# A change to a kernel

A Trainium2 kernel in raw Bass. Each change is traced through the code before it is run; then its result is given, and at the end why.

## The inputs

The reference program's inputs, by name, type and shape:

~~~text
x: float32 [6250, 256]
src: int32 [100000]
dst: int32 [100000]
edge_attr_20: float32 [100000, 20]
L0_gnn_Wf1: float32 [20, 256]
L0_gnn_bf1: float32 [256]
L0_gnn_Wf2: float32 [256, 256]
L0_gnn_bf2: float32 [256]
L0_gnn_Wu1: float32 [256, 256]
L0_gnn_bu1: float32 [256]
L0_gnn_Wu2: float32 [256, 256]
L0_gnn_bu2: float32 [256]
L0_gnn_gamma: float32 [256]
L0_gnn_beta: float32 [256]
L0_mix_Wqkv: float32 [256, 768]
L0_mix_Wproj: float32 [256, 256]
L0_mix_bproj: float32 [256]
L0_mix_ln_g: float32 [256]
L0_mix_ln_b: float32 [256]
L0_mix_Wg1: float32 [256, 64]
L0_mix_bg1: float32 [64]
L0_mix_Wg2: float32 [64, 256]
L0_mix_bg2: float32 [256]
L0_ffn_W_fx: float32 [256, 512]
L0_ffn_b_fx: float32 [512]
L0_ffn_W_x: float32 [256, 512]
L0_ffn_b_x: float32 [512]
L0_ffn_W_slice: float32 [64, 64]
L0_ffn_b_slice: float32 [64]
L0_ffn_W_q: float32 [64, 64]
L0_ffn_W_k: float32 [64, 64]
L0_ffn_W_v: float32 [64, 64]
L0_ffn_W_out: float32 [512, 256]
L0_ffn_b_out: float32 [256]
L0_ffn_temperature: float32 [1, 8, 1, 1]
~~~

## The kernel

This version passes the check below. Parts that the changes do not touch are left out, as marked.

~~~python
from contextlib import ExitStack
import concourse.bass as bass
from concourse import mybir
from concourse.alu_op_type import AluOpType as ALU
# ... lines 5 to 10 stand in the diff
P = 128
NODES, C = 6250, 256
CB = C // P
NT = -(-NODES // P)
TAIL = NODES - (NT - 1) * P
NPAD = NT * P
GT = 7
NG = NT // GT
GC = GT * P
HC = GC // 2
EDGES, EF = 100000, 20
ET = 8
EC = ET * P
NCH = 2 * -(-EDGES // (2 * EC))
EPAD = NCH * EC
TRASH = NODES
PAD_SRC = NODES + P
# ... lines 28 to 34 stand in the diff
HALF = P // 2
MH, MD = 8, 32
GH = C // 4
FH, FD, FG = 8, 64, 64
HG = FH * FG
HGB = HG // P
EPS = 1e-5
BIAS_ROWS = P
LOW_ROW = 32
XW = C + 2
# ... lines 45 to 48 left out
def split_rows(dram, t0, n):
    return dram[ds(t0 * P, n * P), :].rearrange("(t p) c -> p t c", p=P)
# ... lines 51 to 58 left out
def combine_moments(nc, dve, m, t0, n, step, base):
    half = lambda k: m.raw[:, ds(t0, n), k]
    cut = lambda b: b[:, ds(t0, n)]
    s, d, q = (m.tmp[:, k, ds(t0, n)] for k in range(3))
    nc.vector.tensor_tensor(s, half(1), half(4), ALU.add).then_inc(step, 1)
    nc.vector.tensor_tensor(d, half(1), half(4), ALU.subtract).then_inc(step, 1)
    nc.vector.tensor_tensor(q, half(2), half(5), ALU.add).then_inc(step, 1)
    dve.wait_ge(step, base + 3)
    nc.vector.tensor_scalar(cut(m.mean), s, 0.5, None, ALU.mult).then_inc(step, 1)
    nc.vector.scalar_tensor_tensor(out=d, in0=d, scalar=0.25, in1=d, op0=ALU.mult,
                                   op1=ALU.mult).then_inc(step, 1)
    nc.vector.tensor_scalar(q, q, 1.0 / C, EPS, ALU.mult, ALU.add).then_inc(step, 1)
# ... lines 71 to 76 stand in the diff
    for n in range(CLEARS):
        eng.dma_start(flat[:, n * width:(n + 1) * width], g.zeros).then_inc(g.table_clear[k], 16)
def first_layernorm(nc, sem, sb, g):
    parts = [(PART * k, PART) for k in range(4)] + [(NT - 1, 1)]
    x = sb("x_rows_a", [P, NT, C], F32)
    xn = sb("xn_a", [P, NT, C], F32)
    halves = [sb(f"xn_halves{k}", [P, PART, 2, C], F32R) for k in range(2)]
    ones_f = sb("ones_f", [BIAS_ROWS, P], F32)
    x_in = [sem(f"x_in{k}") for k in range(len(parts))]
    tail_clear = sem("a_tail_clear")
# ... lines 87 to 90 left out
    rstd_ready = sem("a_rstd_ready")
    xn_ready = sem("a_xn_ready")
    xn_out = sem("a_xn_out")
    high_ready = sem("a_high_ready")
    low_ready = sem("a_low_ready")
    halves_out = [sem(f"a_halves_out{k}") for k in range(2)]
    zero_ready = sem("a_zero_ready")
    filled = sem("a_filled")
    ones_filled = sem("a_ones_filled")
    weights_in = sem("a_weights_in")
# ... lines 101 to 106 stand in the diff
        @block.sync
        def _(sp):
            for k, (t0, n) in enumerate(parts[:-1]):
                sp.dma_start(x[:, t0:t0 + n, :], split_rows(g.x_dram, t0, n)).then_inc(x_in[k], 16)
            sp.wait_ge(tail_clear, 1)
            sp.dma_start(x[0:TAIL, NT - 1, :], g.x_dram[(NT - 1) * P:NODES, :]).then_inc(x_in[last], 16)
            for k, (t0, n) in enumerate(parts):
                sp.wait_ge(xn_ready, t0 + n)
                sp.dma_start(split_rows(g.xn_dram, t0, n), xn[:, t0:t0 + n, :]).then_inc(xn_out, 16)
                sp.wait_ge(high_ready, k + 1)
# ... lines 117 to 121 left out
            for k in range(2):
                sp.wait_ge(halves_out[k], 16 * len(parts[k::2]))
        @block.gpsimd
        def _(pool):
            nc.gpsimd.memset(g.zeros, 0.0).then_inc(zero_ready, 1)
            nc.gpsimd.memset(g.ident[:], 0.0).then_inc(filled, 1)
            nc.gpsimd.memset(g.earlier[:], 1.0).then_inc(filled, 1)
            pool.wait_ge(filled, 2)
            nc.gpsimd.affine_select(out=g.ident[:], in_=g.ident[:], compare_op=ALU.not_equal, fill=1.0,
                                    base=0, pattern=[[-1, P]], channel_multiplier=1)
# ... lines 132 to 143 stand in the diff
            act.wait_ge(bias_clear, len(g.biases))
# ... lines 145 to 150 stand in the diff
                if k >= 2:
                    act.wait_ge(halves_out[k % 2], 16 * (k // 2))
                nc.scalar.activation(halves[k % 2][:, 0:n, 0, :], xn[:, t0:t0 + n, :], ACT.Copy).then_inc(high_ready, 1)
            for k in range(len(parts)):
                t0, n = parts[k]
                act.wait_ge(var_ready, k + 1)
                nc.scalar.activation(m.rstd[:, t0:t0 + n], m.rstd[:, t0:t0 + n], ACT.Sqrt).then_inc(std_ready, 1)
                if k:
# ... lines 159 to 164 stand in the diff
            for whole, _, _ in g.biases:
                nc.vector.memset(whole[:], 0.0).then_inc(bias_clear, 1)
            nc.vector.memset(ones_f[:], 1.0).then_inc(ones_filled, 1)
            dve.wait_ge(ones_filled, 1)
            nc.vector.tensor_copy(g.ones2[:], ones_f[:])
            def gather_stats(k):
                t0, n = parts[k]
                dve.wait_ge(x_in[k], 16)
                for t in range(t0, t0 + n):
                    nc.vector.bn_stats(m.raw[:, t, :], x[:, t, :]).then_inc(stats, 1)
# ... lines 175 to 192 left out
            for k, (whole, halves, _) in enumerate(g.biases):
# ... lines 194 to 242 left out
T_OUT_PER, K_OUT_PER = 8, 10
SLOTS = 16
EXP_SLOTS = (1, 2, 5, 6)
GRAM_SLOT = 7
PASS_CHUNKS = (4, 4, 6)
PASS_START = (0, 2 * NG, 4 * NG)
assert 7 * NG == NCH // 2
def is_first(v):
    return isinstance(v, int) and v == 0
def is_known(v, value):
    return isinstance(v, int) and v == value
def pair_tiles(k):
# ... lines 255 to 279 stand in the diff
    msg_high = sb("msg_high", [P, 2, 2, C], F32R)
    msg_low = sb("msg_low", [P, 2, 2, C], F32R)
    same = sb("same", [P, 2, ET, P], F32R)
    rank = sb("rank", [P, ET], F32)
    rank_scr = sb("rank_scr", [P, ET, P], mybir.dt.bfloat16)
    redirect = sb("redirect", [P, ET], F32)
    summed = [sb(f"summed{p}", [P, ET, C], F32) for p in range(2)]
    setup = [s[:].rearrange("p t c -> p (t c)") for s in summed]
    src_i = setup[0][:, 0:NCH * ET].bitcast(I32)
    dst_w = setup[0][:, NCH * ET:2 * NCH * ET]
    ends_all = setup[1][:, 0:2 * NW].rearrange("p (k n) -> p k n", k=2)
    extremes = sb("extremes", [NCH, 2, PAIRS], F32)
# ... lines 292 to 302 left out
    row_in = [sem(f"e_row_in{p}") for p in range(2)]
# ... lines 304 to 310 left out
    drow_in = [sem(f"e_drow_in{h}") for h in range(2)]
# ... lines 312 to 323 left out
    out_ready = sem("e_out_ready")
    sum_made = sem("e_sum_made")
    sum_ready = sem("e_sum_ready")
    added = [sem(f"e_added{k}") for k in range(TABLES)]
    xn = sb("xn_stage", [P, GT, C], F32)
    res = sb("res_stage", [P, GT, C], F32)
# ... lines 330 to 355 left out
    def along(eng, chunk, scores=None, gram=None, output=None):
        def group(k, s, share):
# ... lines 358 to 361 left out
            for n in range(PASS_CHUNKS[k]):
                i = PASS_START[k] + PASS_CHUNKS[k] // 2 * s + n // 2
                chunk(i, n % 2, is_known(i, NCH // 2 - 1) and n % 2 == 1,
# ... lines 365 to 367 left out
            with eng.Fori(1, NG - 1) as s:
                group(k, s, share)
            group(k, NG - 1, share)
        groups(0, scores)
        groups(1, gram)
        groups(2, output)
    with nc.Block() as block:
        @block.sync
        def _(sp):
# ... lines 377 to 390 stand in the diff
            def chunk(i, p, last, work):
                c = 2 * i + p
                goes_on = not is_known(i, NCH // 2 - 1)
                for j in range(PAIRS):
                    if j == 0:
                        if goes_on:
                            sp.wait_ge(same_ready, PAIRS * (c + 1))
                            load_src(c + 2, p)
                        if not last:
# ... lines 400 to 414 left out
            def scores(s, slot):
                if slot == 12 and not is_known(s, NG - 1):
                    sp.wait_ge(t_made, T_SCORES + 4 * s + 4)
                    sp.wait_ge(stats, GT * s + GT)
                    load_stage(s + 1)
            def gram(s, slot):
                if slot == 0:
                    if is_first(s):
                        sp.wait_ge(t_made, T_SCORES + 4 * NG)
                        sp.wait_ge(stats, NT)
                    else:
                        sp.wait_ge(gram_made, 1 + GT * s)
                    load_stage(s)
            def store_res(s):
                sp.wait_ge(res_ready, 4 * s + 4)
                sp.dma_start(split_rows(g.res_dram, s * GT, GT), res[:]).then_inc(res_out, 16)
            def load_x(s):
                if not is_first(s):
                    sp.wait_ge(res_out, 16 * s)
                if is_known(s, NG - 1):
                    sp.dma_start(res[:, 0:GT - 1, :], split_rows(g.x_dram, s * GT, GT - 1)).then_inc(x_in, 16)
                    sp.dma_start(res[0:TAIL, GT - 1, :], g.x_dram[(NT - 1) * P:NODES, :]).then_inc(x_in, 16)
                else:
                    sp.dma_start(res[:], split_rows(g.x_dram, s * GT, GT)).then_inc(x_in, 16)
            def output(s, slot):
                if slot == 0 and is_first(s):
                    sp.wait_ge(gram_made, 1 + NT)
                    load_stage(0)
                if slot == 4:
                    if not is_first(s):
# ... lines 445 to 470 left out
        def _(pool):
            def gather(c, j):
                pool.wait_ge(gath_copied, PAIRS * c + j + 1)
                for t in range(2):
                    n = ET * c + 2 * j + t
                    nc.gpsimd.indirect_dma_start(
                        gathered[:, j, t, :], None, g.xn_dram,
                        bass.IndirectOffsetOnAxis(ap=dst_all[:, n:n + 1], axis=0)).then_inc(late_in[j], 16)
            def scatter(c, j):
                if j == 0:
# ... lines 481 to 493 stand in the diff
            is_wide = pool.value_load(wide_i[0:1, 0:1], min_val=0, max_val=1)
            with pool.If(is_wide > 0):
                gather(0, 0)
                gather(0, 1)
                for c in range(NCH):
                    for j in range(PAIRS):
                        n = PAIRS * c + j + 2
                        if n < NW:
                            gather(n // PAIRS, n % PAIRS)
                        scatter(c, j)
            with pool.Else():
                for j in range(PAIRS):
                    pool.sem_inc(late_in[j], 32 * NCH)
                for c in range(NCH):
# ... lines 508 to 514 stand in the diff
            def hidden(c, h, f):
                pe.wait_ge(attr_ready, 2 * c + h + 1)
                if not (is_first(c) and h == 0 and f == 0):
                    pe.wait_ge(hid_ready, 4 * c + 2 * h + f)
                T.matmul(hps[:], wf1_parts[:, ds(f * P, P)], attr_parts[:, h, :],
                         start=True, stop=True).then_inc(hid_made, 1)
            def gather(c, j):
                pe.wait_ge(spread_ready, PAIRS * c + j + 1)
                pe.wait_ge(window_in[j], 16 * (c + 1))
                if not (is_first(c) and j == 0):
# ... lines 525 to 529 left out
            def filt(c, j):
                pe.wait_ge(hid_ready, 4 * c + (2 if j < 2 else 4))
                if not (is_first(c) and j < 2):
# ... lines 533 to 540 left out
            def merge(c, p, j):
                pe.wait_ge(low_ready, PAIRS * c + j + 1)
                pe.wait_ge(same_ready, PAIRS * c + j + 1)
                if not (is_first(c) and j == 0):
                    pe.wait_ge(sum_ready, PAIRS * c + j)
                for t in range(2):
                    for k, half in enumerate((msg_high, msg_low)):
# ... lines 548 to 550 left out
            def chunk(i, p, last, work):
                c = 2 * i + p
                for j in range(PAIRS):
# ... lines 554 to 564 left out
                    elif not is_first(c):
                        merge(c - 1, 1 - p, PAIRS - 1)
                    work(j)
            def turn_rows(out, rows, n_tiles):
                for t in range(n_tiles):
                    for b in range(CB):
                        mm = T.transpose(out[:, ds((t * CB + b) * P, P)], rows[:, t, ds(b * P, P)], g.ident[:])
# ... lines 572 to 596 left out
            def gram(s, slot):
# ... lines 598 to 601 left out
                if GRAM_SLOT <= slot < GRAM_SLOT + GT:
                    t = slot - GRAM_SLOT
                    pe.wait_ge(k_free, 1 + K_GRAM + 4 * s + 4)
                    pe.wait_ge(t_free, 1 + T_GRAM + GT * s + t)
                    rows = rows_of(s * GT + t)
                    for f in range(CB):
                        mm = T.transpose(bankT[0:rows, ds(f * P, P)], turnedT[:, f, ds(t * P, rows)], g.ident[:])
                    mm.then_inc(t_made, 1)
                if GRAM_SLOT < slot <= GRAM_SLOT + GT:
# ... lines 611 to 613 left out
                    pe.wait_ge(node_ready, GT * s + t + 1)
                    rows = rows_of(s * GT + t)
                    for b in range(CB):
                        mm = T.matmul(bankG[:, ds(b * C, C)], xn[0:rows, t, ds(b * P, P)], e_node[0:rows, t % 2, :],
                                      start=is_first(s) and t == 0 and b == 0,
                                      stop=is_known(s, NG - 1) and t == GT - 1 and b == CB - 1,
# ... lines 620 to 637 left out
            def output(s, slot):
                t0, k0 = T_OUT + T_OUT_PER * s, K_OUT + K_OUT_PER * s
                if is_first(s) and slot == 0:
                    context()
                if is_first(s) and slot == 1:
# ... lines 643 to 670 left out
                if slot >= 12:
# ... lines 672 to 674 left out
                    for n, t in enumerate(pair_tiles(k)):
# ... lines 676 to 683 left out
            for t in range(ET):
                mm = T.transpose((bankT, bankK)[t // 4][0:NCH, ds(t % 4 * P, P)],
                                 dst_w.rearrange("p (c t) -> p t c", t=ET)[:, t, :], g.ident[:])
# ... lines 687 to 691 left out
            along(pe, chunk, scores, gram, output)
            merge(NCH - 1, 1, PAIRS - 1)
        @block.scalar
        def _(act):
            A = nc.scalar
            def silu(c, h, f):
                act.wait_ge(hid_made, 4 * c + 2 * h + f + 1)
                if not is_first(c):
                    act.wait_ge(filt_made, PAIRS * (c - 1) + 2 * h + 2)
                A.activation(hidT[:, h, f, :], hps[:], ACT.Silu, bias=g.bf1[:, f:f + 1]).then_inc(hid_ready, 1)
# ... lines 702 to 709 stand in the diff
                act.wait_ge(attr_in[h], 48 * (c + 1))
                if not is_first(c):
                    act.wait_ge(hid_made, 4 * (c - 1) + 2 * h + 2)
                A.activation(attr_parts[:, h, :], attr[:, h, :], ACT.Copy).then_inc(attr_rounded, 1)
            def high_half(c, j):
                act.wait_ge(msg_ready, PAIRS * c + j + 1)
                A.activation(msg_high[:, j % 2, :, :], msg[:, j % 2, :, :], ACT.Copy).then_inc(high_ready, 1)
            def copy_rows(c, j):
                act.wait_ge(gath_made, PAIRS * c + j + 1)
                if not is_first(c):
# ... lines 720 to 722 left out
            def chunk(i, p, last, work):
                c = 2 * i + p
                for j in range(PAIRS):
# ... lines 726 to 738 left out
                    elif not is_first(c):
# ... lines 740 to 752 left out
            def gram(s, slot):
                if slot in EXP_SLOTS:
# ... lines 755 to 757 left out
                    if is_first(s):
                        act.wait_ge(maxed, CB)
                    act.wait_ge(k_made, K_GRAM + 4 * s + j + 1)
                    act.wait_ge(t_made, T_GRAM + GT * s)
# ... lines 762 to 778 left out
                    act.wait_ge(k_made, k0 + 2 + j + 1)
                    A.activation(gate[:, f, ds(h * HC, HC)], bankK[:, 0:HC], ACT.Sigmoid,
                                 bias=g.bg2[:, f:f + 1]).then_inc(k_free, 1)
            act.wait_ge(win_step, WIN_ENDS)
            with nc.allow_non_contiguous_dma(reason="four hundred numbers"):
                act.dma_start(g.ends_dram.rearrange("k (c t) -> c k t", t=PAIRS), extremes[:]).then_inc(ends_out, 16)
            act.wait_ge(ends_out, 16)
            act.dma_start(ends_all.rearrange("p k n -> p (k n)"),
                         g.ends_dram.rearrange("(a k) n -> a (k n)", a=1).to_broadcast([P, 2 * NW])).then_inc(ends_in, 16)
            for h in range(2):
# ... lines 789 to 797 stand in the diff
        def _(dve):
            V = nc.vector
            def low_attr(c, h):
                dve.wait_ge(attr_rounded, 2 * c + h + 1)
                V.tensor_tensor(attr_parts[64:SPAN, h, :], attr[64:SPAN, h, :],
                                attr_parts[64:SPAN, h, :].bitcast(F32), ALU.subtract).then_inc(attr_ready, 1)
            def indicate(c, j):
                if j % 2 == 0:
                    dve.wait_ge(drow_in[j // 2], 16 * (c + 1))
                if not (is_first(c) and j < 2):
                    dve.wait_ge(gath_made, PAIRS * c + j - 1)
                V.tensor_scalar(spread[:, j % 2, :], dst_row[:, j // 2, ds(j % 2 * PC, PC)],
# ... lines 810 to 815 left out
            def equal(i, p, t):
                c = 2 * i + p
                if t == 0:
                    dve.wait_ge(row_in[p], 16 * i + 16)
                    if not is_first(i):
                        dve.wait_ge(sum_made, PAIRS * (c - 1))
                row = src_row[:, p, ds(t * P, P)]
                col = src_f[:, ds(c * ET + t, 1)]
                V.tensor_scalar(same[:, p, t, :], row, col, None, ALU.is_equal)
                op = V.scalar_tensor_tensor(out=rank_scr[:, t, :], in0=row, scalar=col, in1=g.earlier[:],
                                            op0=ALU.is_equal, op1=ALU.mult, accum_out=rank[:, t:t + 1])
                if t % 2:
                    op.then_inc(same_ready, 1)
            def out_rows(i, p):
                c = 2 * i + p
                dve.wait_ge(same_ready, PAIRS * c + PAIRS)
# ... lines 832 to 841 stand in the diff
                dve.wait_ge(late_in[j], 32 * (c + 1))
                dve.wait_ge(filt_made, PAIRS * c + j + 1)
                if not (is_first(c) and j < 2):
                    dve.wait_ge(sum_made, PAIRS * c + j - 1)
                V.tensor_tensor(msg[:, j % 2, :, :], fps[j % 2][:].rearrange("p (t c) -> p t c", c=C),
                                gathered[:, j, :, :], ALU.mult).then_inc(msg_ready, 1)
            def chunk(i, p, last, work):
                c = 2 * i + p
                for j in range(PAIRS):
                    message(i, p, j)
# ... lines 852 to 865 left out
            def scores(s, slot):
                if slot < 4:
                    if slot == 0:
                        dve.wait_ge(stage_in, 16 * (s + 1))
                    for t in pair_tiles(slot):
                        V.bn_stats(m.raw[:, s * GT + t, :], xn[:, t, :]).then_inc(stats, 1)
# ... lines 872 to 884 left out
                if slot == 10:
                    dve.wait_ge(k_made, K_FOLD + 1)
                    V.tensor_tensor(g.bg1f[:], bankK[0:GH, 0:1], g.bg1[:], ALU.add).then_inc(k_free, 1)
# ... lines 888 to 900 left out
            def gram(s, slot):
                if is_first(s) and slot == 0:
                    dve.wait_ge(std_ready, 1)
                if GRAM_SLOT <= slot < GRAM_SLOT + GT:
                    t = slot - GRAM_SLOT
                    rows = rows_of(s * GT + t)
                    dve.wait_ge(t_made, T_GRAM + GT * s + t + 1)
                    dve.wait_ge(gram_made, 1 + GT * s + max(t - 1, 0))
                    V.tensor_copy(e_node[0:rows, t % 2, :], bankT[0:rows, 0:C]).then_inc(node_ready, 1)
                    dve.wait_ge(node_ready, GT * s + t + 1)
                    dve.sem_inc(t_free, 1)
            def context():
# ... lines 913 to 917 left out
                V.tensor_reduce(g.k_tot[:], g.k_sum[:], X, ALU.add).then_inc(stage, 1)
# ... lines 919 to 933 left out
            def output(s, slot):
                t0, k0 = T_OUT + T_OUT_PER * s, K_OUT + K_OUT_PER * s
                if is_first(s) and slot == 0:
                    context()
                if is_first(s) and slot == 1:
                    queries()
                if slot < 4:
                    if slot == 0:
                        dve.wait_ge(stage_in, 16 * (2 * NG + s + 1))
                    before = t0 + slot - 1 if slot >= 2 else t0 - T_OUT_PER + slot + 3
                    dve.wait_ge(t_made, before)
                    for n, t in enumerate(pair_tiles(slot)):
                        op = V.tensor_scalar(xhat[:, slot % 2, n, :], xn[:, t, :], m.mean[:, ds(s * GT + t, 1)],
                                             m.rstd[:, ds(s * GT + t, 1)], ALU.subtract, ALU.mult)
                    op.then_inc(xhat_ready, 1)
                if 4 <= slot < 8:
# ... lines 950 to 954 left out
                    V.tensor_tensor(res[:, here, :], res[:, here, :], xn[:, here, :], ALU.add).then_inc(presum_ready, 1)
# ... lines 956 to 962 left out
                if slot >= 12:
# ... lines 964 to 968 left out
                    V.tensor_tensor(res[:, here, :], bankK[:, 0:len(tiles) * C].rearrange("p (t c) -> p t c", c=C),
                                    res[:, here, :], ALU.add).then_inc(res_ready, 1)
# ... lines 971 to 977 left out
            V.tensor_reduce(half_f[:], g.earlier[:].rearrange("p (e k) -> p e k", k=2)[:, :, 1], X, ALU.add)
            V.tensor_copy(src_f[:], src_i).then_inc(cols_ready, 1)
            V.tensor_copy(trash_f[:], g.trash_i[:]).then_inc(cols_ready, 1)
            dve.wait_ge(cols_ready, 2)
            V.tensor_scalar(to_trash[:], src_f[:], trash_f[:, 0:1], -1.0, ALU.subtract, ALU.mult).then_inc(cols_ready, 1)
            dve.wait_ge(cols_ready, 3)
            dve.wait_ge(win_turned, 1)
            for k, bank in enumerate((bankT, bankK)):
                turned = bank[0:NCH, :].rearrange("c (t e) -> c t e", e=PC)
# ... lines 987 to 1003 left out
            V.tensor_scalar(window_row[:], ends_all[:, 0, :], half_f[:, 0:1], None, ALU.add).then_inc(win_step, 1)
# ... lines 1005 to 1008 left out
            for t in range(ET):
# ... lines 1010 to 1012 left out
def update_nodes(nc, sem, sb, g):
# ... lines 1014 to 1030 left out
    parts_in = [sem(f"u_parts_in{p}") for p in range(2)]
    weights = update_weights(sb, g)
    weights_in = sem("u_weights_in")
    res_in = sem("u_res_in")
    agg_ready = sem("u_agg_ready")
    turned = sem("u_turned")
    turn_copied = sem("u_turn_copied")
    hid_made = sem("u_hid_made")
    hid_ready = sem("u_hid_ready")
    h_made = sem("u_h_made")
    h_ready = sem("u_h_ready")
    stats = sem("u_stats")
    chain = sem("u_chain")
# ... lines 1044 to 1050 stand in the diff
    wu1h, wu1l = sb("wu1h", [P, CB, C], F32R), sb("wu1l", [P, CB, C], F32R)
    wu2h, wu2l = sb("wu2h", [P, CB, C], F32R), sb("wu2l", [P, CB, C], F32R)
    wu_high, wu_low = sem("u_wu_high"), sem("u_wu_low")
    turn_low = sem("u_turn_low")
    hid_rounded, hid_lowered = sem("u_hid_rounded"), sem("u_hid_lowered")
    hT = sb("hT", [P, CB, NPAD], F32)
    raw = sb("bn_raw", [P, CB, 2 * NG, 6], F32)
    mv = sb("bn_mv", [P, CB, 2], F32)
    sd = sb("bn_sd", [P, CB], F32)
    scale = sb("bn_scale", [P, CB], F32)
    shift = sb("bn_shift", [P, CB], F32)
    flat = [part[p][0][:].rearrange("p t c -> p (t c)") for p in range(2)]
    w_logit = flat[0][:, 0:CB * HG].rearrange("p (b n) -> p b n", b=CB)
    spread = flat[1][0:BIAS_ROWS, 0:HG]
    turn = [g.ps[0], g.ps[1]]
    ups = [g.ps[2], g.ps[3]]
    hps = [g.ps[4], g.ps[5]]
    bps = [g.ps[6], g.ps[7]]
    FOLD_BIAS = 7
    heads = lambda ap: ap.rearrange("p (h n) -> p h n", h=FH)
    wide = lambda ap, n: ap.unsqueeze(2).to_broadcast([n, FH, FG])
    with nc.Block() as block:
        @block.sync
# ... lines 1074 to 1084 stand in the diff
                pe.wait_ge(agg_ready, s + 1)
                for k in pairs:
                    if 4 * s + k >= 2:
                        pe.wait_ge(turn_low, 4 * s + k - 1)
                    for t in range(2 * k, min(2 * k + 2, GT)):
                        for b in range(CB):
                            mm = nc.tensor.transpose(turn[k % 2][:, ds((t % 2 * CB + b) * P, P)],
                                                     part[s % 2][0][:, t, ds(b * P, P)], g.ident[:])
                    mm.then_inc(turned, 1)
            def product(s, h, wh, wl, high, low, bank, made, ready):
                for f in range(CB):
# ... lines 1096 to 1098 left out
                    for b in range(CB):
                        for k, (x, y) in enumerate(((wh, high), (wh, low), (wl, high))):
# ... lines 1101 to 1127 left out
            for s in range(NG):
                pe.wait_ge(norm_ready, CB * (s + 1))
                for k in range(4):
                    if 4 * s + k >= 2:
                        pe.wait_ge(back_ready, 4 * s + k - 1)
                    for t in range(2 * k, min(2 * k + 2, GT)):
# ... lines 1134 to 1138 left out
        def _(act):
            with nc.allow_non_contiguous_dma(reason="bias columns: a few hundred elements"):
# ... lines 1141 to 1146 left out
                act.dma_start(temp[:], w["ffn_temperature"].rearrange("a h b c -> (a b c) h").to_broadcast([P, FH]))\
# ... lines 1148 to 1176 left out
                    copy_sums(s + 1)
            act.wait_ge(chain, 3)
            nc.scalar.activation(sd[:], sd[:], ACT.Sqrt).then_inc(chain, 1)
            act.wait_ge(chain, 8)
            for s in range(NG):
                for f in range(CB):
                    cols = hT[:, f, ds(s * GC, GC)]
                    nc.scalar.activation(cols, cols, ACT.Identity, bias=shift[:, f:f + 1],
                                         scale=scale[:, f:f + 1]).then_inc(norm_ready, 1)
            act.wait_ge(step, MOMENT_STEPS)
# ... lines 1187 to 1193 stand in the diff
                    nc.gpsimd.tensor_tensor(hid_low[:, j % CB, cols], hidT[s % 2][:, j % CB, cols],
                                            hid_high[:, j % CB, cols].bitcast(F32),
                                            ALU.subtract).then_inc(hid_lowered, 1)
        @block.vector
        def _(dve):
            def low_sums(s):
                for k in range(4):
                    n = 2 if k < 3 else 1
                    dve.wait_ge(turn_copied, 4 * s + k + 1)
                    cols = ds(k * 2 * P, n * P)
# ... lines 1204 to 1208 left out
            def fold_slices():
                dve.wait_ge(fold, 5)
                dve.wait_ge(folded, 1)
                nc.vector.tensor_tensor(heads(bias[:]), heads(g.ps[2][0:1, :]),
                                        b_slice[:].unsqueeze(1).to_broadcast([1, FH, FG]), ALU.add).then_inc(fold, 1)
# ... lines 1214 to 1219 left out
                dve.wait_ge(logit_w, CB)
                nc.vector.tensor_copy(g.logit_high[:], w_logit).then_inc(logit_w, 1)
                dve.wait_ge(logit_w, CB + 1)
                nc.vector.tensor_tensor(g.logit_low[:], w_logit, g.logit_high[:].bitcast(F32), ALU.subtract)
                dve.wait_ge(folded, 2)
                nc.vector.tensor_copy(spread, g.ps[3][0:BIAS_ROWS, :]).then_inc(fold, 1)
                dve.wait_ge(fold, 8)
                nc.vector.tensor_copy(g.logit_bias[:], spread).then_inc(fold, 1)
                dve.wait_ge(fold, 9)
                low = slice(LOW_ROW, LOW_ROW + 1)
# ... lines 1230 to 1238 stand in the diff
                nc.vector.tensor_copy(high[:], w_f[:]).then_inc(wu_high, 1)
                dve.wait_ge(wu_high, k + 1)
                nc.vector.tensor_tensor(low[:], w_f[:], high[:].bitcast(F32), ALU.subtract).then_inc(wu_low, 1)
            low_sums(0)
            nc.vector.memset(ends[:], 0.0).then_inc(fold, 1)
            dve.wait_ge(fold, 1)
            for k in (0, LOW_ROW):
                nc.vector.memset(ends[:, k:k + 1], 1.0).then_inc(fold, 1)
            dve.wait_ge(slice_in, 80)
            nc.vector.tensor_scalar(temp[:], temp[:], 0.1, 5.0, ALU.max, ALU.min).then_inc(fold, 1)
            dve.wait_ge(fold, 4)
            nc.vector.reciprocal(inv_temp[:], temp[:]).then_inc(fold, 1)
            for s in range(NG):
# ... lines 1252 to 1254 left out
                for j in range(4):
                    h, f = j // CB, j % CB
                    dve.wait_ge(h_made, 4 * s + j + 1)
                    nc.vector.tensor_scalar(hT[:, f, ds(s * GC + h * HC, HC)], hps[f][:, 0:HC],
                                            g.bu2[:, f:f + 1], None, ALU.add).then_inc(h_ready, 1)
# ... lines 1260 to 1264 left out
            for f in range(CB):
                nc.vector.bn_aggr(mv[:, f, :], raw[:, f, :, :]).then_inc(chain, 1)
            dve.wait_ge(chain, 2)
            nc.vector.tensor_scalar(sd[:], mv[:, :, 1], EPS, None, ALU.add).then_inc(chain, 1)
            fold_slices()
            dve.wait_ge(chain, 4)
            nc.vector.reciprocal(sd[:], sd[:]).then_inc(chain, 1)
            dve.wait_ge(chain, 5)
            nc.vector.tensor_tensor(scale[:], g.gamma[:], sd[:], ALU.mult).then_inc(chain, 1)
            dve.wait_ge(chain, 6)
# ... lines 1275 to 1281 stand in the diff
                    dve.wait_ge(back_made, 4 * s + k + 1)
                    here = g.res[:, ds(s * GT + 2 * k, n), :]
                    nc.vector.tensor_tensor(here, bps[k % 2][:, 0:n * C].rearrange("p (t c) -> p t c", c=C),
                                            here, ALU.add).then_inc(back_ready, 1)
                    dve.wait_ge(back_ready, 4 * s + k + 1)
                    for t in range(s * GT + 2 * k, s * GT + 2 * k + n):
                        nc.vector.bn_stats(m.raw[:, t, :], g.res[:, t, :]).then_inc(row_stats, 1)
            dve.wait_ge(row_stats, NT)
            combine_moments(nc, dve, m, 0, NT, step, 0)
            dve.wait_ge(root, 1)
            nc.vector.reciprocal(m.rstd[:], m.rstd[:])
def slice_tokens(nc, sem, sb, g):
# ... lines 1294 to 1328 left out
    wide = lambda ap: ap.unsqueeze(2).to_broadcast([P, FH, FG])
    blocks = lambda ap: ap.rearrange("p (b n) -> p b n", b=CB)
    def is_before(t, bound):
        return isinstance(t, int) and t < bound
    def exists(t):
        return not (isinstance(t, int) and t >= NT)
# ... lines 1335 to 1343 left out
    with nc.Block() as block:
        @block.tensor
        def _(pe):
# ... lines 1347 to 1371 left out
            def tokens(t, r):
                rows = rows_of(t)
                pe.wait_ge(x_low, t + 1)
                pe.wait_ge(w_high, 2 * t + 2)
                for x, y in ((wh, x2h), (wh, x2l), (wl, x2h)):
                    if x is wl:
                        pe.wait_ge(w_low, 2 * t + 2)
                    for q in range(HGB):
                        mm = nc.tensor.matmul(acc[q][:, 0:XW], x[r % 2][0:rows, ds(q * P, P)], y[r % 2][0:rows, :],
# ... lines 1381 to 1397 left out
        def _(act):
# ... lines 1399 to 1432 left out
        def _(pool):
# ... lines 1434 to 1448 left out
        def _(dve):
            V = nc.vector
            def normalise(t, r):
                if not is_before(t, RING):
                    dve.wait_ge(x_low, t - RING + 1)
                V.tensor_scalar(x2[r][:, 0:C], g.res[:, t, :], m.mean[:, ds(t, 1)], m.rstd[:, ds(t, 1)],
# ... lines 1455 to 1459 left out
            def shift(t, r):
# ... lines 1461 to 1463 left out
                V.tensor_tensor(heads(ex[r][:]), heads(lps[r % 2][:]), wide(neg_max[r % 2][:]),
                                ALU.add).then_inc(shifted, 1)
            def divide(t, r):
                dve.wait_ge(exp_ready, t + 1)
                V.tensor_reduce(tot[r % 2][:], heads(ex[r][:]), X, ALU.add).then_inc(sum_ready, 1)
# ... lines 1469 to 1489 left out
def slice_attention(nc, sem, sb, g):
# ... lines 1491 to 1516 left out
    wide = lambda ap: ap.unsqueeze(2).to_broadcast([FG, FH, FG])
    with nc.Block() as block:
        @block.sync
        def _(sp):
# ... lines 1521 to 1526 left out
        def _(dve):
            V = nc.vector
            for q in range(HGB):
                V.tensor_scalar(norm[:, q, 0:1], acc[q][:, C:C + 1], EPS, None, ALU.add).then_inc(vec, 1)
# ... lines 1531 to 1548 left out
            V.tensor_tensor(heads(at[:]), heads(g.ps[7][0:FG, :]), wide(neg[:]), ALU.add).then_inc(vec, 1)
            dve.wait_ge(expo, 1)
            V.tensor_reduce(tot[:], heads(at[:]), X, ALU.add).then_inc(vec, 1)
# ... lines 1552 to 1563 left out
        def _(act):
# ... lines 1565 to 1567 left out
        def _(pe):
# ... lines 1569 to 1608 left out
def slice_output(nc, sem, sb, g):
# ... lines 1610 to 1620 left out
    with nc.Block() as block:
        @block.tensor
        def _(pe):
# ... lines 1624 to 1638 left out
        def _(act):
# ... lines 1640 to 1644 left out
        def _(dve):
# ... lines 1646 to 1654 left out
            def add(k):
                n = min(2, NT - 2 * k)
                dve.wait_ge(multiplied, 2 * k + n)
                here = g.res[:, ds(2 * k, n), :]
                nc.vector.tensor_tensor(here, yps[k % 8][:, 0:n * C].rearrange("p (t c) -> p t c", c=C), here,
                                        ALU.add).then_inc(ready, 1)
            for u in range(NT):
                low(u)
                if u % 2 and u >= 3:
                    add(u // 2 - 1)
            add(NT // 2 - 1)
            add(NT // 2)
        @block.sync
        def _(sp):
            done = 0
            whole = NT - 1
            for t0 in range(0, whole, 8):
                sp.wait_ge(ready, t0 // 2 + 4)
                sp.dma_start(split_rows(g.out_dram, t0, 8), g.res[:, t0:t0 + 8, :]).then_inc(stored[0], 16)
                done += 16
            sp.wait_ge(ready, -(-NT // 2))
            sp.dma_start(g.out_dram[whole * P:NODES, :], g.res[0:TAIL, whole, :]).then_inc(stored[1], 16)
            sp.wait_ge(stored[0], done)
            sp.wait_ge(stored[1], 16)
def gps_layer(nc, w, x, attr_T, src_rows, src_cols, dst_cols, dst_rows, out):
    with ExitStack() as ctx:
        def sem(name):
            return ctx.enter_context(nc.semaphore(name))
        def sb(name, shape, dt):
            return ctx.enter_context(nc.sbuf_tensor(name, shape, dt))
        def scoped(stage, *args):
            with ExitStack() as inner:
                stage(nc, sem, lambda *a: inner.enter_context(nc.sbuf_tensor(*a)), *args)
        g = Shared()
        g.w, g.x_dram, g.attr_T, g.out_dram = w, x, attr_T, out
        g.src_rows, g.src_cols, g.dst_cols, g.dst_rows = src_rows, src_cols, dst_cols, dst_rows
# ... lines 1691 to 1696 stand in the diff
        g.ident = sb("ident", [P, P], F32)
        g.earlier = sb("earlier", [P, P], F32)
        g.trash_i = sb("trash_i", [P, 1], I32)
        g.mom = Moments(sb, "mom")
        g.ones2 = sb("ones2", [BIAS_ROWS, P], F32R)
        g.biases = []
        g.bf2, g.bproj, g.b_out = (bias_row(sb, g, name) for name in ("gnn_bf2", "mix_bproj", "ffn_b_out"))
        with ExitStack() as mixing:
            sb_mix = lambda *a: mixing.enter_context(nc.sbuf_tensor(*a))
# ... lines 1706 to 1708 left out
            g.table_clear = [sem(f"table_clear{k}") for k in range(TABLES)]
# ... lines 1710 to 1721 left out
        g.res = sb("res", [P, NT, C], F32)
# ... lines 1723 to 1733 left out
def kernel(**inputs):
# ... lines 1735 to 1744 left out
    arrays = {
        "x": a["x"], "attr_T": attr_T, "src_rows": src.reshape(NCH, EC),
        "src_cols": np.ascontiguousarray(src.reshape(-1, P).T),
        "dst_cols": np.ascontiguousarray(dst.reshape(-1, P).T),
        "dst_rows": dst.reshape(NCH, EC),
# ... lines 1750 to 1754 left out
    declare = lambda name, v: nc.dram_tensor(name, v.shape, mybir.dt.from_np(v.dtype), kind="ExternalInput").ap()
# ... lines 1756 to 1758 left out
    out = nc.dram_tensor("out", (NODES, C), F32, kind="ExternalOutput").ap()
# ... lines 1760 to 1762 left out
~~~

## The check

Each version is built for the chip and then run in the instruction-level simulator with its race detector on. The run must end, and the outputs must be finite and agree with the reference within bounds. A version can fail by a data race, a semaphore race, a deadlock, NaN or inf, wrong values, a read of memory that it has not written, or a refusal by the build. The simulator fills memory that was never written with NaN and refuses most reads of bytes that still belong to an earlier tile. The race detector takes semaphore waits and drains, with what follows from them, as order. Queue order serves between TensorE's matmuls and transposes, except in the row-tile case below; on another engine it does not order a compute instruction's write after an earlier compute instruction's read, whatever the distance. It also counts as data races, when nothing orders them, two engines on one PSUM bank and 32-partition quadrant, reads included; two matmuls from different row tiles of one tiling mode into one bank and quadrant; and two Pool instructions in which different Q7 cores both read or both write the same 16 partitions, the cores being counted from each operand's start partition. A wait on an engine's compute instruction covers its earlier compute instructions. Most reads of SBUF or PSUM bytes last written under another tensor's name are refused, padding included.

## Change 1, to the kernel above

~~~diff
--- before.py
+++ after.py
@@ -5,6 +5,7 @@
 F32 = mybir.dt.float32
 F32R = mybir.dt.float32r
 I32 = mybir.dt.int32
+I16 = mybir.dt.int16
 ACT = mybir.ActivationFunctionType
 X = mybir.AxisListType.X
 ds = bass.ds
@@ -28,7 +29,9 @@
 ROWS = -(-(PAD_SRC + 1) // P) * P
 CLEARS = 8
 PART = 12
-TABLES = 2
+TABLES = 4
+FIRST_TABLES = 2
+FIRST_CHUNKS = 1
 PAIRS = ET // 2
 PC = 2 * P
 NW = NCH * PAIRS
@@ -71,6 +74,13 @@
     dve.wait_ge(step, base + 6)
     nc.vector.tensor_tensor(cut(m.rstd), q, d, ALU.add).then_inc(step, 1)
 MOMENT_STEPS = 7
+def table_of(c, t):
+    return t % FIRST_TABLES if isinstance(c, int) and c < FIRST_CHUNKS else t % TABLES
+def added_by(k, c, t):
+    early = FIRST_CHUNKS * ET // FIRST_TABLES if k < FIRST_TABLES else 0
+    if isinstance(c, int) and c < FIRST_CHUNKS:
+        return (c * ET + t - k) // FIRST_TABLES + 1 if k < FIRST_TABLES else 0
+    return early + ET // TABLES * (c - FIRST_CHUNKS) + (t - k) // TABLES + 1
 def clear_table(eng, g, k):
     flat = g.sums_dram[k].rearrange("(p r) c -> p (r c)", p=P)
     width = g.zeros.shape[1]
@@ -101,6 +111,9 @@
     bias_clear = sem("a_bias_clear")
     bias_in = sem("a_bias_in")
     halved = sem("a_halved")
+    ids = sb("edge_ids", [NCH, 2, EC], I32)
+    ids16 = sb("edge_ids16", [NCH, 2, EC], I16)
+    ids_in, ids_ready, ids_out = sem("a_ids_in"), sem("a_ids_ready"), sem("a_ids_out")
     m = g.mom
     last = len(parts) - 1
     with nc.Block() as block:
@@ -132,12 +145,16 @@
             nc.gpsimd.affine_select(out=g.earlier[:], in_=g.earlier[:], compare_op=ALU.is_gt, fill=0.0,
                                     base=0, pattern=[[-1, P]], channel_multiplier=1)
             nc.gpsimd.iota(g.trash_i[:], pattern=[[0, 1]], base=TRASH, channel_multiplier=1)
+            pool.wait_ge(ids_in, 32)
+            nc.gpsimd.tensor_copy(ids16[:], ids[:]).then_inc(ids_ready, 1)
             for k, (t0, n) in enumerate(parts):
                 pool.wait_ge(high_ready, k + 1)
                 nc.gpsimd.tensor_tensor(halves[k % 2][:, 0:n, 1, :], xn[:, t0:t0 + n, :],
                                         halves[k % 2][:, 0:n, 0, :].bitcast(F32), ALU.subtract).then_inc(low_ready, 1)
         @block.scalar
         def _(act):
+            for k, rows in enumerate((g.src_rows, g.dst_rows)):
+                act.dma_start(ids[:, k, :], rows).then_inc(ids_in, 16)
             with nc.allow_non_contiguous_dma(reason="bias columns: a few hundred elements"):
                 for t, src in g.weights:
                     act.dma_start(t[:], src).then_inc(weights_in, 16)
@@ -145,6 +162,8 @@
             for whole, _, row in g.biases:
                 for k in (0, LOW_ROW):
                     act.dma_start(whole[k:k + 1, :], row).then_inc(bias_in, 16)
+            act.wait_ge(ids_ready, 1)
+            act.dma_start(g.ids16_dram, ids16[:].rearrange("c k n -> c (k n)")).then_inc(ids_out, 16)
             def high_half(k):
                 t0, n = parts[k]
                 act.wait_ge(xn_ready, t0 + n)
@@ -159,6 +178,7 @@
                     high_half(k - 1)
             high_half(last)
             act.wait_ge(weights_in, 16 * len(g.weights))
+            act.wait_ge(ids_out, 16)
         @block.vector
         def _(dve):
             nc.vector.memset(x[:, NT - 1, :], 0.0).then_inc(tail_clear, 1)
@@ -255,25 +275,24 @@
     return range(2 * k, min(2 * k + 2, GT))
 def messages_and_attention(nc, sem, sb, g):
     HE = EC // 2
-    PER = ET // TABLES
     SPAN = 2 * 32 + EF
     attr = sb("attr", [SPAN, 2, HE], F32)
     attr_parts = sb("attr_parts", [SPAN, 2, HE], F32R)
     wf1_raw = sb("wf1_raw", [SPAN, C], F32)
     wf1_parts = sb("wf1_parts", [SPAN, C], F32R)
-    src_row = sb("src_row", [P, 2, EC], I32)
+    src_row = sb("src_row", [P, 2, EC], I16)
     src_f = sb("src_f", [P, NCH * ET], F32)
     to_trash = sb("to_trash", [P, NCH * ET], F32)
     trash_f = sb("trash_f", [P, 1], F32)
     dst_all = sb("dst_all", [P, NCH * ET], I32)
-    dst_row = sb("dst_row", [P, 2, HE], I32)
+    dst_row = sb("dst_row", [P, 2, HE], I16)
     window = sb("window", [P, PAIRS, C], F32R)
     spread = sb("spread", [P, 2, PC], F32R)
     window_row = sb("window_row", [P, NW], F32)
     half_f = sb("half_f", [P, 1], F32)
     base_i = sb("base_i", [1, NW], I32)
     wide_i = sb("wide_i", [1, 1], I32)
-    out_idx = [sb(f"out_idx{p}", [P, ET], I32) for p in range(2)]
+    out_idx = sb("out_idx", [P, NCH * ET], I32)
     hidT = sb("hidT", [P, 2, CB, HE], F32)
     gathered = sb("gathered", [P, PAIRS, 2, C], F32)
     msg = sb("msg", [P, 2, 2, C], F32)
@@ -377,14 +396,14 @@
             def load_stage(s):
                 sp.dma_start(xn[:], split_rows(g.xn_dram, s * GT, GT)).then_inc(stage_in, 16)
             def load_src(c, p):
-                sp.dma_start(src_row[:, p, :], g.src_rows[ds(c, 1), :].to_broadcast([P, EC])).then_inc(row_in[p], 16)
+                sp.dma_start(src_row[:, p, :], g.ids16_dram[ds(c, 1), 0:EC].to_broadcast([P, EC])).then_inc(row_in[p], 16)
             def load_attr(c, h):
                 for copy in range(3):
                     sp.dma_start(attr[32 * copy:32 * copy + EF, h, :],
                                  g.attr_T[:, ds(c * EC + h * HE, HE)]).then_inc(attr_in[h], 16)
             def load_dst(c, h):
                 sp.dma_start(dst_row[:, h, :],
-                             g.dst_rows[ds(c, 1), h * HE:(h + 1) * HE].to_broadcast([P, HE])).then_inc(drow_in[h], 16)
+                             g.ids16_dram[ds(c, 1), EC + h * HE:EC + (h + 1) * HE].to_broadcast([P, HE])).then_inc(drow_in[h], 16)
             def load_window(c, j):
                 base = sp.value_load(base_i[0:1, ds(PAIRS * c + j, 1)], min_val=0, max_val=2 * NPAD - P)
                 sp.dma_start(window[:, j, :].bitcast(F32), g.xhl_dram[ds(base, P), :]).then_inc(window_in[j], 16)
@@ -481,13 +500,14 @@
                     pool.wait_ge(out_ready, c + 1)
                 pool.wait_ge(sum_ready, PAIRS * c + j + 1)
                 for t in range(2 * j, 2 * j + 2):
-                    k = t % TABLES
-                    if c == 0 and t < TABLES:
+                    k = table_of(c, t)
+                    before = added_by(k, c, t) - 1
+                    if before == 0:
                         pool.wait_ge(g.table_clear[k], 16 * CLEARS)
                     else:
-                        pool.wait_ge(added[k], 16 * (PER * c + t // TABLES))
+                        pool.wait_ge(added[k], 16 * before)
                     nc.gpsimd.indirect_dma_start(
-                        g.sums_dram[k], bass.IndirectOffsetOnAxis(ap=out_idx[c % 2][:, t:t + 1], axis=0),
+                        g.sums_dram[k], bass.IndirectOffsetOnAxis(ap=out_idx[:, ET * c + t:ET * c + t + 1], axis=0),
                         summed[c % 2][:, t, :], None, compute_op=ALU.add).then_inc(added[k], 16)
             nc.gpsimd.memset(attr[:], 0.0).then_inc(cleared, 1)
             pool.wait_ge(win_step, WIN_DONE)
@@ -508,7 +528,7 @@
                     for j in range(PAIRS):
                         scatter(c, j)
             for k in range(TABLES):
-                pool.wait_ge(added[k], 16 * PER * NCH)
+                pool.wait_ge(added[k], 16 * added_by(k, NCH - 1, ET - TABLES + k))
         @block.tensor
         def _(pe):
             T = nc.tensor
@@ -702,8 +722,9 @@
             def copy_sums(c, p, j):
                 act.wait_ge(sum_made, PAIRS * c + j + 1)
                 if not (isinstance(c, int) and c < 2):
-                    for k in range(TABLES):
-                        act.wait_ge(added[k], 16 * PER * (c - 1))
+                    for t in range(2 * j, 2 * j + 2):
+                        k = table_of(c - 2, t)
+                        act.wait_ge(added[k], 16 * added_by(k, c - 2, t))
                 A.activation(summed[p][:, ds(2 * j, 2), :], sps[:].rearrange("p (t c) -> p t c", c=C),
                              ACT.Copy).then_inc(sum_ready, 1)
             def high_attr(c, h):
@@ -789,9 +810,11 @@
                 high_attr(0, h)
             for h, f in ((0, 0), (0, 1), (1, 0)):
                 silu(0, h, f)
-            for k in range(TABLES):
+            for k in range(FIRST_TABLES):
                 clear_table(act, g, k)
             copy_rows(0, 0)
+            for k in range(FIRST_TABLES, TABLES):
+                clear_table(act, g, k)
             along(act, chunk, scores, gram, output)
             copy_sums(NCH - 1, 1, PAIRS - 1)
         @block.vector
@@ -832,10 +855,8 @@
                 V.scalar_tensor_tensor(out=redirect[:], in0=rank[:], scalar=0.0, in1=to_trash[:, ds(c * ET, ET)],
                                        op0=ALU.is_gt, op1=ALU.mult).then_inc(redirected, 1)
                 dve.wait_ge(redirected, c + 1)
-                if not is_first(i):
-                    for k in range(TABLES):
-                        dve.wait_ge(added[k], 16 * PER * (c - 1))
-                V.tensor_tensor(out_idx[p][:], redirect[:], src_f[:, ds(c * ET, ET)], ALU.add).then_inc(out_ready, 1)
+                V.tensor_tensor(out_idx[:, ds(c * ET, ET)], redirect[:], src_f[:, ds(c * ET, ET)],
+                                ALU.add).then_inc(out_ready, 1)
             def message(i, p, j):
                 c = 2 * i + p
                 dve.wait_ge(gath_copied, PAIRS * c + j + 1)
@@ -1044,7 +1065,10 @@
     norm_ready = sem("u_norm_ready")
     back_made = sem("u_back_made")
     back_ready = sem("u_back_ready")
-    part = [[sb(f"part{p}{k}", [P, GT, C], F32) for k in range(TABLES)] for p in range(2)]
+    part = [[sb(f"part{p}{k}", [P, GT, C], F32) for k in range(2)]
+            + [g.res[:, (2 * p + k) * GT:(2 * p + k + 1) * GT, :] for k in range(2)] for p in range(2)]
+    RES_SPLIT = 4 * GT
+    two_ready, late_ready = sem("u_two_ready"), sem("u_late_ready")
     agg_high, agg_low = sb("agg_high", [P, CB, GC], F32R), sb("agg_low", [P, CB, GC], F32R)
     hid_high, hid_low = sb("hid_high", [P, CB, GC], F32R), sb("hid_low", [P, CB, GC], F32R)
     hidT = [part[p][1][:].rearrange("p t c -> p (t c)").rearrange("p (b n) -> p b n", b=CB) for p in range(2)]
@@ -1074,11 +1098,18 @@
         def _(sp):
             for s in range(NG):
                 if s >= 2:
+                    sp.wait_ge(agg_ready, s - 1)
+                for k in (2, 3):
+                    sp.dma_start(part[s % 2][k], split_rows(g.sums_dram[k], s * GT, GT)).then_inc(parts_in[s % 2], 16)
+                if s == 2:
+                    sp.dma_start(g.res[:, RES_SPLIT:NT, :], split_rows(g.res_dram, RES_SPLIT, NT - RES_SPLIT)).then_inc(res_in, 16)
+                if s >= 2:
                     sp.wait_ge(turned, 4 * (s - 1))
                     sp.wait_ge(hid_lowered, 4 * (s - 1))
-                for k in range(TABLES):
+                for k in range(2):
                     sp.dma_start(part[s % 2][k][:], split_rows(g.sums_dram[k], s * GT, GT)).then_inc(parts_in[s % 2], 16)
-            sp.dma_start(g.res[:], split_rows(g.res_dram, 0, NT)).then_inc(res_in, 16)
+            sp.wait_ge(agg_ready, NG)
+            sp.dma_start(g.res[:, 0:RES_SPLIT, :], split_rows(g.res_dram, 0, RES_SPLIT)).then_inc(res_in, 16)
         @block.tensor
         def _(pe):
             def turn_sums(s, pairs):
@@ -1187,7 +1218,14 @@
             nc.scalar.activation(m.rstd[:], m.rstd[:], ACT.Sqrt).then_inc(root, 1)
         @block.gpsimd
         def _(pool):
+            def late_sums(s):
+                pool.wait_ge(parts_in[s % 2], 64 * (s // 2 + 1))
+                c, d = part[s % 2][2:]
+                nc.gpsimd.tensor_tensor(c, c, d, ALU.add).then_inc(late_ready, 1)
+            late_sums(0)
             for s in range(NG):
+                if s + 1 < NG:
+                    late_sums(s + 1)
                 for j in range(4):
                     cols = ds(j // CB * HC, HC)
                     pool.wait_ge(hid_rounded, 4 * s + j + 1)
@@ -1230,9 +1268,12 @@
                 nc.vector.tensor_tensor(g.logit_bias[low, :], spread[low, :], g.logit_bias[low, :].bitcast(F32),
                                         ALU.subtract)
             def gather_sums(s):
-                dve.wait_ge(parts_in[s % 2], 32 * (s // 2 + 1))
-                a, b = part[s % 2]
-                nc.vector.tensor_tensor(a[:], a[:], b[:], ALU.add).then_inc(agg_ready, 1)
+                dve.wait_ge(parts_in[s % 2], 64 * (s // 2 + 1))
+                a, b, c, _ = part[s % 2]
+                nc.vector.tensor_tensor(a[:], a[:], b[:], ALU.add).then_inc(two_ready, 1)
+                dve.wait_ge(two_ready, s + 1)
+                dve.wait_ge(late_ready, s + 1)
+                nc.vector.tensor_tensor(a[:], a[:], c, ALU.add).then_inc(agg_ready, 1)
             gather_sums(0)
             dve.wait_ge(weights_in, 16 * len(weights))
             for k, (w_f, high, low) in enumerate(((g.wu1, wu1h, wu1l), (g.wu2, wu2h, wu2l))):
@@ -1275,7 +1316,7 @@
             nc.vector.tensor_tensor(shift[:], mv[:, :, 0], scale[:], ALU.mult).then_inc(chain, 1)
             dve.wait_ge(chain, 7)
             nc.vector.tensor_tensor(shift[:], g.beta[:], shift[:], ALU.subtract).then_inc(chain, 1)
-            dve.wait_ge(res_in, 16)
+            dve.wait_ge(res_in, 32)
             for s in range(NG):
                 for k in range(4):
                     n = 2 if k < 3 else 1
@@ -1691,6 +1732,7 @@
         g.xn_dram = nc.dram_tensor("xn_rows", [NPAD, C], F32).ap()
         g.xhl_dram = nc.dram_tensor("xn_halves", [2 * NPAD, C], F32).ap()
         g.res_dram = nc.dram_tensor("res_rows", [NPAD, C], F32).ap()
+        g.ids16_dram = nc.dram_tensor("id_rows", [NCH, 2 * EC], I16).ap()
         g.ends_dram = nc.dram_tensor("window_ends", [2, NW], F32).ap()
         g.sums_dram = [nc.dram_tensor(f"sums{k}", [ROWS, C], F32).ap() for k in range(TABLES)]
         g.ps = [ctx.enter_context(nc.psum_tensor(f"bank{b}", [P, 512], F32)) for b in range(8)]
~~~

### Trace

**Step 1. The diff, hunk by hunk.**
- `I16` is added.
- `TABLES` goes from 2 to 4. `FIRST_TABLES = 2` and `FIRST_CHUNKS = 1` appear.
- `table_of` and `added_by` map (chunk, tile) to a table and to a count of its scatters.
- First stage: `ids` and `ids16`, [98, 2, 1024] each, with three semaphores. Act loads, Pool converts, act stores to `ids16_dram` and waits at the end.
- Messages stage: `src_row` and `dst_row` become int16. `out_idx` becomes one [P, 784] tensor. SP loads from `ids16_dram`.
- Pool `scatter`, its final wait and act `copy_sums` use the new counts.
- Act clears tables 0 and 1, then 2 and 3 after `copy_rows(0, 0)`.
- DVE `out_rows` loses its waits on `added`.
- Update stage: four parts per parity, two of them views of `g.res`. Pool `late_sums`, a two-step `gather_sums`, a split load of `g.res`, and `res_in` at 32.
- The DRAM tensor `id_rows` is declared.

**Step 2. Does the scatter count match the increments?** NCH = 98, ET = 8.
- Chunk 0, tables 0 and 1: t=0 and t=1 give `before` = 0, so `table_clear[0]` and `[1]` at 128. t=2 gives k=0, count 2//2+1 = 2, `before` = 1. t=7 gives k=1, `before` = 3.
- Chunk 1: t=0 gives 4+0+0+1-1 = 4, which matches the four earlier adds. t=2 gives k=2 and 0, so the wait is on `table_clear[2]`. t=4 gives k=0 and 5. t=6 gives k=2 and 1.
- Chunk 2: t=0 gives 6, t=2 gives 2.
- Final: `added_by(0, 97, 4)` = 4+192+1+1 = 198 = 4+2·97. For k=2 it is 194 = 2·97.

Each table has one accumulate in flight, since each waits for all its predecessors. That is what the Trainium skill's DMA page asks of accumulating DMAs on the same bytes. It also means a wait at 16·n can be met only by the n-th add.

**Step 3. Can `copy_sums` take the wrong branch with a loop register?** `table_of(c - 2, t)` treats a symbolic chunk as late. `for n in range(PASS_CHUNKS[k])` with `PASS_START[0]` = 0 gives i = 0, 1 for s = 0. The loop `eng.Fori(1, NG - 1)` starts at s = 1, so i ≥ 2 and c ≥ 4. A call with c-1 still has c-2 ≥ 1. The only use of chunk 0 as c-2 is c = 2, at i = 1; the line that unrolls s = 0 is left out, but `is_first` and the loop's start at 1 imply it.

Trips:
- c=2, j=1: t=2, 3 wait for added[0] and [1] at 16·2, which are chunk 0's adds of those very tiles.
- c=3, j=1: t=2, 3 wait for added[2] and [3] at 16·(0+0+0+1).
- c=97, j=2: t=4 waits added[0] at 16·(4+188+1+1) = 16·194. Chunk 95's t=4 is add 4+2·94+2 = 194.

The wait covers exactly the two tiles that `summed[p][:, ds(2 * j, 2), :]` overwrites. It is narrower than before, yet sufficient.

**Step 4. What did the removed DVE waits protect?** They stood just before the write of `out_idx[p]`, guarding old indices against a scatter still reading them. Now chunk c writes `out_idx[:, ds(c * ET, ET)]`, columns 8c to 8c+7, once only. The scatter reads column `ET * c + t` after `out_ready` at c+1.

Could `redirect` have relied on them? Its write comes before the removed waits. The wait in chunk c stood before that chunk's own read of `redirect`, so it never covered the last reader before the next write. Its guard is therefore elsewhere and remains. `rank` is read by the instruction that `dve.wait_ge(redirected, c + 1)` covers.

**Step 5. Table clears.** `clear_table` reads `g.zeros`, [P, 1600], since 50·256/8 = 1600. Each table gets 8·16 = 128, and Pool waits 128 on all four before the first scatter to each. Act issues the late clears without a wait before `along`, so Pool's chunk 1 cannot starve. Whether the memory behind `g.zeros` is reused early is decided by left-out lines.

**Step 6. The int16 ids.** Two loads of [98, 1024] fill all of `ids`. `pool.wait_ge(ids_in, 32)` is the full sum. The Pool copy converts int32 to int16 in SBUF; the largest id, PAD_SRC = 6378, fits and is exact in fp32. Act waits `ids_ready` before storing and `ids_out` 16 before its stage ends.

Deadlock? Pool's copy depends only on loads that act issues first; act's `high_half` comes after `ids_ready`. No cycle.

The broadcast loads move int16 to int16, so no cast is asked of SP. `tensor_scalar` and `scalar_tensor_tensor` convert stream elements to fp32, against an fp32 `col`. Source columns 0:1024 and destination columns 1024+512h are within 2048.

Space: 8192+4096 bytes are added beside 50176·2+49152+512 = 150016, giving 162304. The persistent tensors are partly left out, so the sum stays open, with about 50 KB spare. The messages stage shrinks: -4096-2048+3072.

**Step 7. Update stage, the `g.res` views.** Parity 0 uses tiles 0–13, parity 1 tiles 14–27; `RES_SPLIT` = 28.
- s=0: four loads bring `parts_in[0]` to 64. Pool and DVE both wait 64. Pool forms c+d; DVE adds a+b, waits `two_ready` 1 and `late_ready` 1, adds c, and raises `agg_ready` to 1.
- s=2: SP waits `agg_ready` ≥ 1 before overwriting c and d. DVE's read of c is finished; Pool's read of d is ordered through `late_ready`. Both earlier waits at 64 were met by then, so the new increments towards 128 cannot satisfy them.
- s=6: `agg_ready` ≥ 5, target 256. The same chain holds.
- The end: `sp.wait_ge(agg_ready, NG)` precedes the load of tiles 0–27. Tiles 28–48 loaded at s=2 are disjoint from all parts. DVE waits 32, both loads.

**Step 8. Can Pool's placement deadlock?** In iteration s, `late_sums(s + 1)` waits for loads s+1, which SP gates on `turned` and `hid_lowered` ≥ 4s, work of chunks up to s-1. Pool has issued those, 4 per chunk. `agg_ready` ≥ s needs only `gather_sums(s-1)`. DVE's `gather_sums(s+1)` already needed those same gates for parts 0 and 1, so its new wait on `late_ready` s+2 adds no dependency on chunk s's hidden work. For s=0, `late_sums(1)` needs only ungated loads.

**Step 9. Legality and tables' contents.** `late_sums` works in SBUF only, fp32, all operands starting at partition 0, so each Q7 core keeps its own partitions. Tables 2 and 3 are cleared over all 6400 rows, so reading 6272 finds written data. Nine semaphores are added; the total cannot be formed.

**Step 10. Weighing.** No fault was found. The riskiest new access is the overwrite of the `g.res` views at s ≥ 2, closed by `sp.wait_ge(agg_ready, s - 1)` together with `dve.wait_ge(late_ready, s + 1)`. What remains open is unseen: the storage behind `g.zeros`, SBUF space in the first stage and the semaphore count. The version is expected to pass.

Verdict before the run: it passes the check (chance of passing: 82 in 100).

### Result

The version passed the check. It also gave the right result on a Trainium2 chip.

## Why change 1 passed

A near version failed with a data race:

~~~text
RaceCondition: Single-core race (core 0)
WRITE(summed1) without proper synchronization with prior op READ(summed1) that updates e_added0 to 128, but this WRITE only waited on e_added0 >= 112. The prior op is SDMA packets on SWDGE queue 0 (qPoolDynamic) engines 0,1,2,3,4,5,6,7,8,9,10,11,12,13,14,15 (#14 on engine 0).
Prior Instruction I-10846 :  PL DMACopy out=[dt.float32@sums0_set:[[256, 6400], [1, 256]]] in=[dt.float32@summed1_set+1536:[[2048, 128], [1, 256]], dt.int32@out_idx_set+14:[[784, 128], [1, 1]], R[Pool_last_index_10844]] queue=qPoolDynamic mode=Copy oob_is_err=True cce_op=AluOpType.add single_packet=False ant_dge_precooked=False  update:S[e_added0]+=16
[cut]
~~~

From that version to this one (the hunks that bear on the fault; 5 others are left out):

~~~diff
--- before.py
+++ after.py
@@ -32,5 +32,5 @@
 TABLES = 4
 FIRST_TABLES = 2
-FIRST_CHUNKS = 2
+FIRST_CHUNKS = 1
 PAIRS = ET // 2
 PC = 2 * P
~~~

The weakest place is act's choice of table. `table_of` and `added_by` use the early branch only where `isinstance(c, int) and c < FIRST_CHUNKS`. `copy_sums` passes `c - 2`, and `eng.Fori(1, NG - 1)` begins with c = 4 held in a register. The last pair runs a chunk late (visible in `merge(c - 1, 1 - p, PAIRS - 1)`; act's own call in `chunk` is left out, but its closing `copy_sums(NCH - 1, 1, PAIRS - 1)` after `along` shows the same lag), so the first symbolic `copy_sums` is chunk 3, j = 3, asking about chunk 1.

With `FIRST_CHUNKS = 2`, chunk 1's t = 6 went to table 0 as its eighth add, 128. The symbolic call took the late branch: table 2, count 2·(1-2)+1+1 = 0, a wait for nothing. Act's last wait on table 0 was chunk 1's t = 4, the seventh add, 112. The message shows exactly this: `summed1_set+1536` is tile 6, `out_idx_set+14` is chunk 1's t = 6, 128 against 112.

With `FIRST_CHUNKS = 1` chunk 1 is late whether known or symbolic. Its t = 6 is table 2's second add, and the wait is 32. Chunk 0 is asked about only from chunk 2, which is unrolled. The deciding rule is the detector's, from the message: a write to `summed1` needs a wait that covers the scatter reading it.

The trace in hindsight. The forecast was right. Step 3 decided it: "A call with c-1 still has c-2 ≥ 1" covers the call carried into the first symbolic trip, where the near version broke. It rested on left-out lines for the unrolled s = 0 and for act's carried call. Step 10 ranked the `g.res` views as riskiest; the near run concerns `summed1` instead.



Step 4 left the guard on `redirect` unnamed. Steps 5, 6 and 9 left open the memory behind `g.zeros`, first-stage space and the semaphore total. The simulator pass settles these for the check, and the build for space and semaphores; the chip run gave the right result.

To carry over. When a schedule changes after its first chunks and the choice tests for a known integer, take the first symbolic loop trip, subtract every lag (here one chunk carried over and two for buffer reuse), and check that the result already lies past the switch.
